# A change to a kernel

A Trainium2 kernel in raw Bass. Each change is traced through the code before it is run; then its result is given, and at the end why.

## The inputs

From the reference program:

~~~python
kernel_name = 'mk_flamingo_gated_d2_seqx_r8_5b5477'
~~~

The reference program's inputs, by name, type and shape:

~~~text
x: float32 [32, 128, 128]
ctx_1024: float32 [32, 128, 128]
mask_Bx1xSxS2_ik1: int32 [32, 1, 128, 128]
g_xattn: float32 [2]
g_ffn: float32 [2]
L0_ffn_Wg: float32 [128, 8]
L0_ffn_W1: float32 [8, 128, 512]
L0_ffn_b1: float32 [8, 512]
L0_ffn_W2: float32 [8, 512, 128]
L0_ffn_b2: float32 [8, 128]
L1_xattn_igate_w: float32 [8, 384]
L1_xattn_igate_b: float32 [8]
L1_xattn_fgate_w: float32 [8, 384]
L1_xattn_fgate_b: float32 [8]
L1_xattn_ln_scale: float32 [128]
L1_ffn_expert_tokens: float32 [8, 128]
L1_ffn_W1: float32 [8, 128, 512]
L1_ffn_b1: float32 [8, 512]
L1_ffn_W2: float32 [8, 512, 512]
L1_ffn_b2: float32 [8, 512]
L1_ffn_W3: float32 [8, 512, 128]
L1_ffn_b3: float32 [8, 128]
~~~

## The kernel

This version passes the check below. Parts that the changes do not touch are left out, as marked.

~~~python
import concourse.bass as bass
from concourse import mybir
from contextlib import ExitStack
F32 = mybir.dt.float32
F32R = mybir.dt.float32r
BF16 = mybir.dt.bfloat16
I32 = mybir.dt.int32
U32 = mybir.dt.uint32
ALU = mybir.AluOpType
ACT = mybir.ActivationFunctionType
AX = mybir.AxisListType
P = 128
B = 32
E = 8
F = 512
FC = F // P
NH0, DH0 = 16, 8
# ... lines 18 to 29 stand in the diff
def constants():
    import numpy as np
    p = np.arange(P)
    cf = np.zeros((P, CF_W), np.float32)
    cf[:, CF_ID:CF_ID + P] = np.eye(P)
# ... lines 35 to 42 stand in the diff
    cb = np.zeros((P, CB_W), np.float32)
    cb[:, CB_ID:CB_ID + P] = np.eye(P)
    cb[:, CB_UPS:CB_UPS + P] = p[:, None] < p[None, :]
    cb[:, CB_ONE:CB_ONE + P] = 1
# ... lines 47 to 52 stand in the diff
        eng.wait_ge(sem, value)
def wait_apart(eng, sem, value, fence):
    if not isinstance(value, int) or value > 0:
        eng.wait_ge(sem, value)
        fence(eng)
class Chain:
    def __init__(self, eng, sem, i, per):
        self.eng, self.sem, self.base, self.per, self.n = eng, sem, i * (per or 0), per, 0
    def __call__(self, ins, fence=None):
        self.n += 1
        ins.then_inc(self.sem, 1)
        if fence is None:
            self.eng.wait_ge(self.sem, self.base + self.n)
        else:
            wait_apart(self.eng, self.sem, self.base + self.n, fence)
    def end(self):
        assert self.per in (None, self.n), (self.n, self.per)
def skewed(eng, n, stages, unroll=2):
    leads = [lead for lead, _ in stages]
    def step(j):
        for lead, stage in stages:
            if 0 <= j + lead < n:
                stage(j + lead, (j + lead) % 2, (j + lead) // 2)
    first = 2 + max(0, -min(leads))
    first += -first % unroll
    last = n - max(0, max(leads))
    last -= (last - first) % unroll
    for j in range(-max(leads), first):
        step(j)
    with eng.Fori(first // unroll, last // unroll) as jj:
        for k in range(unroll):
            for lead, stage in stages:
                at = k + lead
                stage(unroll * jj + at, at % 2, (unroll // 2) * jj + at // 2)
    for j in range(last, n - min(leads)):
        step(j)
def build(nc, cf_d, cb_d, x_d, ctx_d, mask_d, gx_d, gf_d, wg0_d, w01_d, b01_d, w02_d, b02_d, igw_d,
          igb_d, fgw_d, fgb_d, lns_d, tok_d, w11_d, b11_d, w12_d, b12_d, w13_d, b13_d, out_d):
    def dram(name, shape, dt=F32):
        return nc.dram_tensor(name, shape, dt).ap()
# ... lines 93 to 95 left out
    keep = ExitStack()
    def sb(stack, name, shape, dt=F32):
        return stack.enter_context(nc.sbuf_tensor(name, shape, dt))
# ... lines 99 to 104 stand in the diff
    xs = sb(keep, "xs", [P, B, P])
# ... lines 106 to 112 stand in the diff
    wgate = sb(keep, "wgate", [P, 3, 2 * NH1])
    gbias = sb(keep, "gbias", [P, 2, NH1])
    lnsc = sb(keep, "lnsc", [P, P])
    topv = sb(keep, "topv", [P, B, 2])
    topi = sb(keep, "topi", [P, B, 2])
    wt = sb(keep, "wt", [P, B, 2])
    slot = sb(keep, "slot", [P, B, 2], I32)
    src = sb(keep, "src", [P, NT], I32)
# ... lines 121 to 126 left out
    def gfence(g):
        fences[1] = (fences[1] + 1) % 32
        g.tensor_tensor(junk[1][:, fences[1]:fences[1] + 1], half[:], half[:], ALU.mult)
    ident = cf[:, CF_ID:CF_ID + P]
    identb = cb[:, CB_ID:CB_ID + P]
    identb4 = identb.unsqueeze(1).broadcast_to([P, 4, P])
# ... lines 133 to 138 stand in the diff
        braw = sb(st, "braw", [P, BN // P])
# ... lines 140 to 146 stand in the diff
                sp.dma_start(cf[:], cf_d).then_inc(s_c, 16)
                sp.dma_start(cbf[:], cb_d).then_inc(s_c, 16)
                for bd, at in biases:
                    n = bd.shape[0] * bd.shape[1] // P
                    sp.dma_start(braw[:, at // P:at // P + n],
                                 bd.rearrange("e f -> (e f)").rearrange("(p c) -> p c", p=P)).then_inc(s_b, 16)
                for to, row in ((gts[:, 0:2], gx_d), (gts[:, 2:4], gf_d), (gbias[:, 0, :], igb_d),
                                (gbias[:, 1, :], fgb_d), (lnsc[:], lns_d)):
                    sp.dma_start(to, row.rearrange("(a n) -> a n", a=1).broadcast_to([P, row.shape[0]])).then_inc(s_small, 16)
                sp.dma_start(wr[0][:], wg0_d).then_inc(s_small, 16)
# ... lines 157 to 163 stand in the diff
                    sp.dma_start(bparts_d[:, at:at + n].rearrange("t (p c) -> p t c", p=P),
                                 bpart[:, :, at // P:(at + n) // P]).then_inc(s_bp, 16)
                sp.wait_ge(s_bp, 16 * len(biases))
# ... lines 167 to 173 stand in the diff
                    act.dma_start(wr[1][:], tok_d.rearrange("e d -> d e")).then_inc(s_small, 16)
                    for r in range(3):
# ... lines 176 to 178 left out
                nc.scalar.activation(gts[:], gts[:], ACT.Tanh).then_inc(s_t, 1)
            @block.gpsimd
            def _(g):
                g.memset(half[:], -0.5)
                g.memset(brow[:], 0.0).then_inc(s_z, 1)
            @block.vector
# ... lines 185 to 191 stand in the diff
                ch(v.tensor_sub(bmid[:], braw[:], bpart[:, 0, :]))
                ch(v.tensor_copy(bpart[:, 1, :], bmid[:]))
                ch.end()
                v.tensor_sub(bpart[:, 2, :], bmid[:], bpart[:, 1, :]).then_inc(s_p, 1)
                v.wait_ge(s_t, 1)
                v.tensor_scalar(lnsc[:], lnsc[:], gts[:, 1:2], None, ALU.mult)
    def router_pe_dve(st, l):
# ... lines 199 to 204 left out
        o["ps"] = ps(st, f"psR{l}")
        for n in ("xn_ready", "xn_t", "xnT_ready", "score_mm", "score_read", "rt_step"):
            o[n] = sem(st, n + str(l))
        o["stored"] = [sem(st, f"xn_stored{l}{k}") for k in range(2)]
        return o
    def pe_xnT(pe, o):
        def stage(i, k, h):
            pe.wait_ge(o["xn_ready"], i + 1)
            wait(pe, o["score_read"], i)
            nc.tensor.transpose(o["ps"][:, 0:P], o["xn"][:, k, :], ident).then_inc(o["xn_t"], 1)
        return stage
    def pe_score(pe, o, l):
        def stage(i, k, h):
            pe.wait_ge(o["xnT_ready"], i + 1)
            nc.tensor.matmul(o["ps"][:, P:P + E], o["xnT"][:, k, :], wr[l][:], start=True, stop=True).then_inc(o["score_mm"], 1)
        return stage
    def dve_xnT(v, o):
        def stage(i, k, h):
            v.wait_ge(o["xn_t"], i + 1)
            nc.vector.tensor_copy(o["xnT"][:, k, :], o["ps"][:, 0:P]).then_inc(o["xnT_ready"], 1)
        return stage
    def dve_top(v, o):
        def stage(i, k, h):
            v.wait_ge(o["score_mm"], i + 1)
            v.tensor_copy(o["sc"][:], o["ps"][:, P:P + E]).then_inc(o["score_read"], 1)
            wait_apart(v, o["score_read"], i + 1, vfence)
            ch = Chain(v, o["rt_step"], i, 4)
            ch(v.max(o["mx8"][:], o["sc"][:]), vfence)
            ch(v.max_index(o["ix8"][:], o["mx8"][:], o["sc"][:]))
            ch(v.tensor_copy(topv[:, bass.ds(i, 1), :].rearrange("p a c -> p (a c)"), o["mx8"][:, 0:2]))
            ch(v.tensor_copy(topi[:, bass.ds(i, 1), :].rearrange("p a c -> p (a c)"), o["ix8"][:, 0:2]))
            ch.end()
        return stage
    def sp_xn(sp, o, l):
        def stage(i, k, h):
# ... lines 240 to 263 stand in the diff
        mvb = sb(st, "mvb", [P, 2, 2])
# ... lines 265 to 275 stand in the diff
            @block.sync
            def _(sp):
                def load(i, k, h):
                    wait(sp, s["mask_bits"], i - 1)
# ... lines 280 to 304 stand in the diff
                                  cx[:, bass.ds(i, 1), :].rearrange("p a (h d) -> p (a h) d", d=DH0)).then_inc(s["vx_ready"], 1)
                def root1(i, k, h):
                    g.wait_ge(s["var1"], i + 1)
                    g.tensor_tensor(rs[:, k, :], mv[:, k, 1:2], half[:], ALU.pow).then_inc(s["rstd1"], 1)
# ... lines 309 to 315 stand in the diff
                def norm1(i, k, h):
                    wait(v, s["rstd1"], i - 1)
                    wait_apart(v, s_in[k], 48 * (h + 1), vfence)
                    ch = Chain(v, s["x_step"], i, 2)
                    ch(v.bn_stats(st6[:], xs[:, bass.ds(i, 1), :].rearrange("p a d -> p (a d)")), vfence)
                    ch(v.bn_aggr(mv[:, k, :], st6[:]))
                    ch.end()
                    v.tensor_scalar(mv[:, k, 1:2], mv[:, k, 1:2], LN_EPS, None, ALU.add).then_inc(s["var1"], 1)
                    wait(v, s["mask_ready"], i - 1)
                    v.tensor_scalar(nz[:, k, :], mk[:, k, :], 0.0, None, ALU.not_equal).then_inc(s["mask_bits"], 1)
                    v.wait_ge(s["mask_bits"], i + 1)
                    v.reduce_max(anyk[:, k, 0:1], nz[:, k, :], AX.X).then_inc(s["row_any"], 1)
                    v.wait_ge(s["row_any"], i + 1)
                    ch = Chain(v, s["bias_step"], i, 1)
                    ch(v.tensor_scalar(anyk[:, k, 1:2], anyk[:, k, 0:1], BIG, None, ALU.mult))
                    ch.end()
# ... lines 332 to 370 stand in the diff
                    ch(v.scalar_tensor_tensor(xv, at[:].rearrange("p h d -> p (h d)"), gts[:, 0:1], xv, ALU.mult, ALU.add), vfence)
                    ch(v.bn_stats(st6b[:], xv), vfence)
                    ch(v.bn_aggr(mvb[:, k, :], st6b[:]))
                    ch.end()
                    v.tensor_scalar(mvb[:, k, 1:2], mvb[:, k, 1:2], LN_EPS, None, ALU.add).then_inc(s["var2"], 1)
                def norm2(i, k, h):
                    v.wait_ge(s["rstd2"], i + 1)
                    wait(v, o["stored"][k], 16 * h)
# ... lines 379 to 400 stand in the diff
                def first(i, k, h):
                    pe.wait_ge(s["qk_ready"], 2 * i + 2)
                    pe.wait_ge(s["mask_ready"], i + 1)
# ... lines 404 to 447 stand in the diff
        with ExitStack() as st:
            def t(name, shape, dt=F32):
                return sb(st, f"{name}_r{l}", shape, dt)
# ... lines 451 to 458 left out
            cnt, nte, end, off = [t(n, [P, E]) for n in ("cnt", "nte", "end", "off")]
# ... lines 460 to 467 left out
            ohhi = t("ohhi", [P, H, NT], BF16)
            rhs = t("rhs", [P, H, 2, NT], BF16)
# ... lines 470 to 477 stand in the diff
                    pe.wait_ge(s_sel, 1)
                    se = sel[:].rearrange("p e t -> p (e t)")
                    nc.tensor.matmul(pp[:, 0:E * B], cb[:, CB_UPS:CB_UPS + P], se, start=True, stop=True)
                    nc.tensor.matmul(pt[:, 0:E * B], cb[:, CB_ONE:CB_ONE + P], se, start=True, stop=True).then_inc(s_pre, 1)
                    for part in range(TOPK * B // H):
                        pe.wait_ge(s_rhs, part + 1)
                        for m in range(H):
                            last = nc.tensor.matmul(pi[:, 0:2 * NT], ohlo[:, m, :], rhs[:, m].rearrange("p a j -> p (a j)"),
                                                    start=(part == 0 and m == 0), stop=(part == TOPK * B // H - 1 and m == H - 1))
                        last.then_inc(s_inv, 1)
                @block.scalar
                def _(act):
                    if l == 0:
                        act.wait_ge(s_wx, 1)
                        nc.scalar.activation(wx[:], wx[:], ACT.Exp).then_inc(s_we, 1)
                @block.vector
                def _(v):
# ... lines 495 to 541 left out
                    for part in range(TOPK * B // H):
                        ms = slice(part * H, (part + 1) * H)
                        wait(v, s_inv, part)
# ... lines 545 to 547 left out
                        ch(tt(rhs[:, :, 0, :], ohhi[:], cb[:, CB_T + part * H:CB_T + (part + 1) * H].unsqueeze(2).broadcast_to([P, H, NT]), ALU.mult))
                        ts(rhs[:, :, 1, :], ohhi[:], cf[:, CF_P:CF_P + 1], None, ALU.mult).then_inc(s_rhs, 1)
                        v.wait_ge(s_rhs, part + 1)
                    v.wait_ge(s_inv, TOPK * B // H)
                    ch(ts(srcf[:], pi[:, 0:NT], float(P), None, ALU.mult))
                    ch(tt(srcf[:], srcf[:], pi[:, NT:2 * NT], ALU.add))
                    ch(v.tensor_copy(src[:], srcf[:]))
                    ch.end()
# ... lines 556 to 562 stand in the diff
            xg = sb(st, f"xg_f{l}", [P, 2, P])
            act_in = [sb(st, f"in{n}_f{l}", [P, 2, c * P]) for n, (_, c, _, _) in enumerate(layers)]
            hid = [None] + [sb(st, f"h{n}_f{l}", [P, 2, F]) for n in range(1, L)]
            y = sb(st, f"y_f{l}", [P, 2, P])
            ptr = [ps(st, f"pt{n}_f{l}") for n in range(L)]
            pmm = [ps(st, f"pm{n}_f{l}") for n in range(L)]
# ... lines 569 to 574 stand in the diff
            s_h = [sem(st, f"hidden{n}_f{l}") for n in range(L)]
            tl = [2 * (L - 1 - n) + 1 for n in range(L)]
            ml = [2 * (L - 1 - n) for n in range(L)]
            with nc.Block() as block:
                @block.gpsimd
                def _(g):
                    def gather(i, k, h):
                        wait_apart(g, s_t[0], i - 1, gfence)
                        g.tensor_copy(ix[:, k:k + 1], src[:, bass.ds(i, 1)]).then_inc(s_ix, 1)
                        wait_apart(g, s_ix, i + 1, gfence)
# ... lines 585 to 587 left out
                def _(pe):
                    def turn(n):
                        def stage(i, k, h):
                            if n == 0:
                                pe.wait_ge(s_g[k], 16 * (h + 1))
                            else:
                                pe.wait_ge(s_h[n - 1], i + 1)
                            wait(pe, s_in[n], i)
                            a = xg[:, k, :] if n == 0 else hid[n][:, k, :]
                            for c in range(layers[n][1]):
                                last = nc.tensor.transpose(ptr[n][:, c * P:(c + 1) * P], a[:, c * P:(c + 1) * P], ident)
                            last.then_inc(s_t[n], 1)
                        return stage
                    def product(n):
                        w, chunks, cols, _ = layers[n]
                        def stage(i, k, h):
# ... lines 604 to 608 left out
                            for c in range(chunks):
                                last = nc.tensor.matmul(pmm[n][:, 0:cols], act_in[n][:, k, c * P:(c + 1) * P], w(e, c),
# ... lines 611 to 616 left out
                def _(act):
                    def hidden(n):
                        def stage(i, k, h):
                            act.wait_ge(s_m[n], i + 1)
                            wait(act, s_t[n + 1], i - 1)
                            nc.scalar.activation(hid[n + 1][:, k, :], pmm[n][:], layers[n][3]).then_inc(s_h[n], 1)
# ... lines 623 to 625 left out
                def _(v):
                    def inputs(n):
                        def stage(i, k, h):
                            v.wait_ge(s_t[n], i + 1)
                            wait(v, s_m[n], i - 1)
                            nc.vector.tensor_copy(act_in[n][:, k, :], ptr[n][:, 0:layers[n][1] * P]).then_inc(s_in[n], 1)
# ... lines 632 to 634 left out
                        wait(v, s_o[k], 16 * h)
                        nc.vector.tensor_copy(y[:, k, :], pmm[L - 1][:, 0:P]).then_inc(s_h[L - 1], 1)
# ... lines 637 to 653 stand in the diff
    w13 = wts[:, E * F:2 * E * F].rearrange("p (e c d) -> p e c d", e=E, c=FC)
    def gather_pair(g, l, ix, yg, s_ix, s_g, free, free_of):
        def stage(i, k, h):
            wait_apart(g, free, free_of(i), gfence)
            for n in range(TOPK):
                g.tensor_copy(ix[n][:, k:k + 1], slot[:, bass.ds(i, 1), n]).then_inc(s_ix, 1)
            wait_apart(g, s_ix, 2 * i + 2, gfence)
# ... lines 661 to 669 left out
    with ExitStack() as st:
# ... lines 671 to 684 left out
        with nc.Block() as block:
# ... lines 686 to 731 left out
            def _(pe):
                def turn(i, k, h):
                    pe.wait_ge(s["xn_ready"], i + 1)
                    pe.wait_ge(s_ctx, i + 1)
                    wait(pe, s["xT_ready"], i)
                    nc.tensor.transpose(pT[:, 0:P], xn[:, k, :], ident)
                    nc.tensor.transpose(pT[:, P:2 * P], cT_in[:, k, :], ident).then_inc(s["turned"], 1)
                def gate(i, k, h):
                    pe.wait_ge(s["xT_ready"], i + 1)
                    wait(pe, s["gates_read"], i)
                    for r in range(3):
                        last = nc.tensor.matmul(pG[:, 0:2 * NH1], xT[:, k, min(r, 1), :], wgate[:, r, :], start=r == 0, stop=r == 2)
# ... lines 744 to 751 left out
    with ExitStack() as st:
# ... lines 753 to 765 left out
        with nc.Block() as block:
# ... lines 767 to 803 left out
                    v.tensor_copy(to[:, :, 2, :], g4(res)).then_inc(s["parts_ready"], 1)
# ... lines 805 to 809 left out
            def _(pe):
# ... lines 811 to 819 left out
                for n, x in enumerate((parts, nparts)):
                    for g in range(B // 4):
                        last = nc.tensor.transpose(p3[n][0:96, g * P:(g + 1) * P], x[:, g].rearrange("p t c -> p (t c)"), identb)
# ... lines 823 to 825 left out
    with ExitStack() as st:
        qn = sb(st, "qn_c", [P, P])
        qx = sb(st, "qx_c", [P, 2, NH1, 64])
        kx = sb(st, "kx_c", [P, 2, NH1, 64])
        vx = sb(st, "vx_c", [P, 2, NH1, DH1 + 1])
        qT = sb(st, "qT_c", [P, 2, 4, P], F32R)
        kT = sb(st, "kT_c", [P, 2, 4, P], F32R)
        D = sb(st, "D_c", [P, 2, 2, 4 * P])
        C = sb(st, "C_c", [P, 2, 2, 4 * P])
# ... lines 835 to 842 left out
        pqk, ph = ps(st, "pqk_c"), ps(st, "ph_c")
# ... lines 844 to 848 left out
        with nc.Block() as block:
# ... lines 850 to 855 left out
            def _(g):
# ... lines 857 to 861 left out
                def keys(i, k, h):
# ... lines 863 to 867 left out
                    g.tensor_tensor(kx[:, k, :, 32:48], c(i), kx[:, k, :, 0:16], ALU.subtract).then_inc(s["kx_ready"], 1)
                def values(i, k, h):
                    wait_apart(g, s["h_done"], i - 1, gfence)
                    g.tensor_copy(vx[:, k, :, 0:DH1], c(i)).then_inc(s["vx_ready"], 1)
                def root1(i, k, h):
                    g.wait_ge(s["var1"], i + 1)
                    g.tensor_tensor(rs[:, k, :], mv[:, k, 1:2], half[:], ALU.pow).then_inc(s["rstd1"], 1)
                def root2(i, k, h):
                    g.wait_ge(s["var2"], i + 1)
                    g.tensor_tensor(rsb[:, k, :], mvb[:, k, 1:2], half[:], ALU.pow).then_inc(s["rstd2"], 1)
                skewed(g, B, [(2, keys), (0, values), (-1, root1), (-2, root2)])
            @block.vector
            def _(v):
                v.wait_ge(s["init"], 1)
                def query(i, k, h):
# ... lines 883 to 893 left out
                    v.tensor_tensor(qx[:, k, :, 16:32], q, qx[:, k, :, 0:16], ALU.subtract).then_inc(s["qx_ready"], 1)
# ... lines 895 to 925 left out
                    v.tensor_scalar(mvb[:, k, 1:2], mvb[:, k, 1:2], LN_EPS, None, ALU.add).then_inc(s["var2"], 1)
                def norm2(i, k, h):
# ... lines 928 to 934 left out
            def _(act):
                def operands(i, k, h):
                    for n, to in enumerate((qT, kT)):
                        act.wait_ge(s["qk_t"], 2 * i + n + 1)
                        wait(act, s["s_done"], 2 * i - 2)
                        nc.scalar.activation(to[:, k].rearrange("p a b -> p (a b)"), pqk[:], ACT.Copy).then_inc(s["qk_ready"], 1)
# ... lines 941 to 948 left out
            def _(pe):
                mm = nc.tensor.matmul
                h4 = lambda x: x.rearrange("p (t k) -> p t k", t=4)
                def exponents(i, k, h):
                    for r in range(2):
# ... lines 954 to 959 left out
                        for t in range(4):
                            last = mm(pd[r][:, t * P:(t + 1) * P], cb[0:96, bass.ds(CB_SEL + c0 + 2 * t, 1)].broadcast_to([96, P]),
                                      nT3[:, bass.ds(grp, 1), :].rearrange("p g s -> p (g s)"), start=False, stop=True, skip_group_check=True)
                        last.then_inc(s["d_done"], 1)
                def turn(n, i, k):
                    pe.wait_ge(s["qx_ready" if n == 0 else "kx_ready"], i + 1)
                    wait(pe, s["qk_ready"], 2 * i + n)
                    x = (qx, kx)[n]
                    for t in range(4):
                        last = nc.tensor.transpose(pqk[:, t * P:(t + 1) * P], x[:, k, 2 * t:2 * t + 2, :].rearrange("p h d -> p (h d)"), ident)
                    last.then_inc(s["qk_t"], 1)
                def scores(i, k, h):
                    pe.wait_ge(s["qk_ready"], 2 * i + 2)
                    for r in range(2):
                        wait(pe, s["C_ready"], 2 * i + r - 1)
                        rows = slice(64 * r, 64 * r + 64)
                        for t in range(4):
                            last = mm(pq[r][:, t * P:(t + 1) * P], kT[rows, k, t, :], qT[rows, k, t, :], start=True, stop=True)
                        last.then_inc(s["s_done"], 1)
                def weigh(i, k, h):
# ... lines 980 to 982 left out
                    for t in range(4):
                        for r in range(2):
                            hd = 2 * t + r
                            last = mm(ph[:, hd * (DH1 + 1):(hd + 1) * (DH1 + 1)], C[:, k, r, t * P:(t + 1) * P], vx[:, k, hd, :], start=True, stop=True)
# ... lines 987 to 995 left out
    with ExitStack() as st:
# ... lines 997 to 1000 left out
        s_ix, s_x, s_st = sem(st, "ix_ready_e"), sem(st, "x_added_e"), sem(st, "step_e")
# ... lines 1002 to 1032 left out
def kernel(**inputs):
# ... lines 1034 to 1038 left out
    cf, cb = constants()
    for name, a in [("const_f32", cf), ("const_small", cb)] + [(n, np.ascontiguousarray(inputs[n])) for n in INS]:
        arrays[f"in_{name}"] = a
        args.append(nc.dram_tensor(f"in_{name}", a.shape, mybir.dt.from_np(a.dtype), kind="ExternalInput").ap())
    args.append(nc.dram_tensor("out_0", (B, P, P), F32, kind="ExternalOutput").ap())
# ... lines 1044 to 1046 left out
~~~

## The check

Each version is built for the chip and then run in the instruction-level simulator with its race detector on. The run must end, and the outputs must be finite and agree with the reference within bounds. A version can fail by a data race, a semaphore race, a deadlock, NaN or inf, wrong values, a read of memory that it has not written, or a refusal by the build. The simulator fills memory that was never written with NaN and refuses most reads of bytes that still belong to an earlier tile.

## Change 1, to the kernel above

~~~diff
--- before.py
+++ after.py
@@ -18,12 +18,13 @@
 NH1, DH1 = 8, 16
 TOPK = 2
 NT = TOPK * B + E
+SEMS = []
 UPTO = ''
 LN_EPS = 1e-5
 NORM_EPS = 1e-6
 BIG = 1e9
-CF_ID, CF_UPI, CF_IOTA, CF_P, CF_SELM, CF_E, CF_THR, CF_J, CF_W = 0, 128, 256, 384, 385, 897, 1153, 1409, 1481
-CB_ID, CB_UPS, CB_ONE, CB_TRI, CB_SEL, CB_T, CB_W = 0, 128, 256, 384, 512, 544, 608
+CF_ID, CF_UPI, CF_IOTA, CF_P, CF_E, CF_THR, CF_J, CF_W = 0, 128, 256, 384, 385, 641, 897, 969
+CB_ID, CB_UPS, CB_ONE, CB_TRI, CB_SEL, CB_T, CB_SELM, CB_W = 0, 128, 256, 384, 512, 544, 608, 616
 BO = [0, E * F, E * F + E * P, 2 * E * F + E * P, 3 * E * F + E * P]
 BN = 3 * E * F + 2 * E * P
 BN1 = BN - BO[2]
@@ -35,8 +36,6 @@
     cf[:, CF_UPI:CF_UPI + P] = p[:, None] <= p[None, :]
     cf[:, CF_IOTA:CF_IOTA + P] = p
     cf[:, CF_P] = p
-    for t in range(4):
-        cf[(p % 32 == t) | (p % 32 == 4 + t), CF_SELM + t * P:CF_SELM + (t + 1) * P] = -1
     cf[:, CF_E:CF_E + E * B] = np.repeat(np.arange(E), B)
     cf[:, CF_THR:CF_THR + E * B] = np.tile(np.arange(B) * P, E)
     cf[:, CF_J:CF_J + NT] = np.arange(NT)
@@ -47,6 +46,7 @@
     cb[:, CB_TRI:CB_TRI + P] = np.where(p[:, None] <= p[None, :], 0, -1e30)
     cb[:, CB_SEL:CB_SEL + 32] = (p[:, None] % 32 == np.arange(32)) & (p[:, None] < 96)
     cb[:, CB_T:CB_T + TOPK * B] = np.repeat(np.arange(B), TOPK)
+    cb[:, CB_SELM:CB_SELM + 8] = -((p[:, None] % 8 == np.arange(8)) & (p[:, None] % 64 < 24)).astype(np.float32)
     return cf, cb
 def wait(eng, sem, value):
     if not isinstance(value, int) or value > 0:
@@ -99,6 +99,7 @@
     def ps(stack, name, shape=(P, 512), dt=F32):
         return stack.enter_context(nc.psum_tensor(name, list(shape), dt))
     def sem(stack, name):
+        SEMS.append(name)
         return stack.enter_context(nc.semaphore(name))
     cf = sb(keep, "cf", [P, CF_W])
     cb = sb(keep, "cb", [P, CB_W], BF16)
@@ -106,7 +107,6 @@
     cx = sb(keep, "cx", [P, B, P])
     wts = sb(keep, "wts", [P, 2 * E * F + E * FC * F])
     brow = sb(keep, "brow", [P, BN1], BF16)
-    selm = sb(keep, "selm", [P, 4, P], F32R)
     gts = sb(keep, "gts", [P, 4])
     half = sb(keep, "half", [P, 1])
     wr = [sb(keep, "wr0", [P, E]), sb(keep, "wr1", [P, E])]
@@ -133,6 +133,7 @@
     w01 = wts[:, 0:E * F].rearrange("p (e f) -> p e f", e=E)
     w02 = wts[:, E * F:2 * E * F].rearrange("p (e c d) -> p e c d", e=E, c=FC)
     w12 = wts[:, 2 * E * F:].rearrange("p (e c f) -> p e c f", e=E, c=FC)
+    s_w = sem(keep, "weights_in")
     biases = [(b01_d, 0), (b02_d, BO[1]), (b11_d, BO[2]), (b12_d, BO[3]), (b13_d, BO[4])]
     with ExitStack() as st:
         cbf = sb(st, "cbf", [P, CB_W])
@@ -140,7 +141,7 @@
         bmid = sb(st, "bmid", [P, BN // P])
         bpart = sb(st, "bpart", [P, 3, BN // P], BF16)
         s_c, s_small, s_b, s_bp, s_br = [sem(st, n) for n in ("const_in", "small_in", "bias_in", "bias_out", "bias_rows")]
-        s_ch, s_z, s_p, s_t, s_w = [sem(st, n) for n in ("dve_step", "rows_zero", "parts_ready", "tanh_done", "weights_in")]
+        s_ch, s_z, s_p, s_t = [sem(st, n) for n in ("dve_step", "rows_zero", "parts_ready", "tanh_done")]
         with nc.Block() as block:
             @block.sync
             def _(sp):
@@ -157,7 +158,6 @@
                 sp.dma_start(w01, w01_d.rearrange("e d f -> d e f")).then_inc(s_w, 16)
                 for e in range(E):
                     sp.dma_start(w02[:, e], w02_d[e].rearrange("(c p) d -> p c d", p=P)).then_inc(s_w, 16)
-                    sp.dma_start(w12[:, e], w12_d[e].rearrange("(c p) f -> p c f", p=P)).then_inc(s_w, 16)
                 sp.wait_ge(s_p, 1)
                 for bd, at in biases:
                     n = bd.shape[0] * bd.shape[1]
@@ -167,7 +167,6 @@
                 sp.wait_ge(s_z, 1)
                 sp.dma_start(brow[0:3, 0:BO[2]], bparts_d[:, 0:BO[2]]).then_inc(s_br, 16)
                 sp.wait_ge(s_br, 16)
-                sp.wait_ge(s_w, 16 * (1 + 2 * E))
             @block.scalar
             def _(act):
                 with nc.allow_non_contiguous_dma(reason="small weights, transposed on the way in"):
@@ -185,7 +184,6 @@
             def _(v):
                 v.wait_ge(s_c, 32)
                 v.tensor_copy(cb[:], cbf[:])
-                v.tensor_copy(selm[:].rearrange("p a b -> p (a b)"), cf[:, CF_SELM:CF_SELM + 4 * P])
                 v.wait_ge(s_b, 16 * len(biases))
                 ch = Chain(v, s_ch, 0, 3)
                 ch(v.tensor_copy(bpart[:, 0, :], braw[:]))
@@ -240,24 +238,35 @@
             sp.wait_ge(o["xn_ready"], i + 1)
             sp.dma_start(xn_d[l][bass.ts(i, P), :], o["xn"][:, k, :]).then_inc(o["stored"][k], 16)
         return stage
+    HR = 64
+    def head_of(g, t):
+        return 2 * (4 * (g // 2) + t) + g % 2
     with ExitStack() as st:
+        free_at = [2 * E * F]
+        def scratch(words):
+            free_at[0] += words
+            return wts[:, free_at[0] - words:free_at[0]]
         mk = sb(st, "mk", [P, 2, P], I32)
         nz = sb(st, "nz", [P, 2, P])
         anyk = sb(st, "anyk", [P, 2, 2])
-        mb = sb(st, "mb", [P, 2, P], BF16)
+        mb = scratch(B * P // 2).bitcast(BF16).rearrange("p (b k) -> p b k", b=B)
         st6 = sb(st, "st6", [P, 6])
         mv = sb(st, "mv", [P, 2, 2])
         rs = sb(st, "rs", [P, 2, 1])
         qn = sb(st, "qn", [P, P])
-        qx = sb(st, "qx", [P, 2, NH0, 32])
-        kx = sb(st, "kx", [P, 2, NH0, 32])
-        vx = sb(st, "vx", [P, 2, NH0, DH0 + 1])
-        qT = sb(st, "qT", [P, 2, 4, P], F32R)
-        kT = sb(st, "kT", [P, 2, 4, P], F32R)
-        pr = sb(st, "pr", [P, 2, 4, 4 * P])
-        mx = sb(st, "mx", [P, 4, 4])
-        m2 = sb(st, "m2", [P, 4, 32])
-        mT = sb(st, "mT", [P, 2, P], F32R)
+        qr = sb(st, "qr", [P, P])
+        kr = sb(st, "kr", [P, P])
+        qx = sb(st, "qx", [P, 2, NH0, HR], BF16)
+        kx = sb(st, "kx", [P, 2, NH0, HR], BF16)
+        vx = scratch(2 * NH0 * 32).rearrange("p (k h d) -> p k h d", k=2, h=NH0)
+        qT = sb(st, "qT", [P, 2, 8, P], BF16)
+        kT = sb(st, "kT", [P, 2, 8, P], BF16)
+        pr = scratch(2 * 4 * 4 * P).rearrange("p (k g n) -> p k g n", k=2, g=4)
+        mx = sb(st, "mx", [P, 2, 8])
+        mr = sb(st, "mr", [P, 2, 8])
+        m3 = sb(st, "m3", [P, 2, HR], BF16)
+        mT = sb(st, "mT", [P, 2, P], BF16)
+        ao = scratch(2 * 4 * P).rearrange("p (k n) -> p k n", k=2)
         rd = sb(st, "rd", [P, NH0])
         at = sb(st, "at", [P, NH0, DH0])
         st6b = sb(st, "st6b", [P, 6])
@@ -265,11 +274,11 @@
         rsb = sb(st, "rsb", [P, 2, 1])
         p1 = [ps(st, f"p1{k}") for k in range(2)]
         p2 = [ps(st, f"p2{k}") for k in range(2)]
-        pqk, po, pm = ps(st, "pqk"), ps(st, "po"), ps(st, "pm")
+        pqk, po, pv = ps(st, "pqk", (P, 8 * P), BF16), ps(st, "po"), ps(st, "pv")
         o = router_pe_dve(st, 0)
         names = ("mask_bits", "mask_ready", "row_any", "bias_step", "kx_ready", "vx_ready", "var1", "rstd1", "q_step", "qx_ready",
                  "qk_t", "qk_ready", "s1_done", "max_done", "m_step", "m_ready", "m_t", "mT_ready", "s2_done", "exp_done",
-                 "av_done", "o_read", "o_step", "var2", "rstd2", "pool_step", "init_done", "x_step")
+                 "av_done", "ao_ready", "out_t", "o_read", "o_step", "var2", "rstd2", "pool_step", "init_done", "x_step")
         s = {n: sem(st, n + "A") for n in names}
         s_in = [sem(st, f"tile_in{k}") for k in range(2)]
         with nc.Block() as block:
@@ -280,25 +289,31 @@
                     sp.dma_start(xs[:, bass.ds(i, 1), :], x_d[bass.ds(i, 1), :, :].rearrange("a s d -> s a d")).then_inc(s_in[k], 16)
                     sp.dma_start(cx[:, bass.ds(i, 1), :], ctx_d[bass.ds(i, 1), :, :].rearrange("a s d -> s a d")).then_inc(s_in[k], 16)
                     sp.dma_start(mk[:, k, :], mask_d[bass.ds(i, 1), :, :, :].rearrange("a b q k -> (a b q) k")).then_inc(s_in[k], 16)
-                skewed(sp, B, [(4, load), (-2, sp_xn(sp, o, 0))])
+                skewed(sp, B, [(5, load), (-4, sp_xn(sp, o, 0))])
                 for k in range(2):
                     sp.wait_ge(o["stored"][k], 16 * B // 2)
+                sp.wait_ge(s_w, 16 * (1 + E))
             @block.gpsimd
             def _(g):
+                g.memset(kx[:], 0.0)
                 g.memset(qx[:], 0.0)
-                g.memset(kx[:], 0.0)
-                g.memset(m2[:], 0.0)
-                g.memset(vx[:], 1.0).then_inc(s["init_done"], 1)
+                g.memset(m3[:], 0.0)
+                g.memset(vx[:, :, :, DH0 + 1:], 0.0)
+                g.memset(vx[:, :, :, DH0:DH0 + 1], 1.0).then_inc(s["init_done"], 1)
                 g.wait_ge(s["init_done"], 1)
                 def keys(i, k, h):
                     wait(g, s["qk_t"], 2 * i - 2)
                     wait_apart(g, s_in[k], 48 * (h + 1), gfence)
                     c = cx[:, bass.ds(i, 1), :].rearrange("p a (h d) -> p (a h) d", d=DH0)
-                    ch = Chain(g, s["pool_step"], i, 1)
-                    ch(g.tensor_copy(kx[:, k, :, 0:8].bitcast(F32R), c), gfence)
-                    ch.end()
-                    g.tensor_copy(kx[:, k, :, 8:16].bitcast(F32R), c)
-                    g.tensor_tensor(kx[:, k, :, 16:24], c, kx[:, k, :, 0:8], ALU.subtract).then_inc(s["kx_ready"], 1)
+                    r = kr[:].rearrange("p (h d) -> p h d", d=DH0)
+                    ch = Chain(g, s["pool_step"], i, 4)
+                    ch(g.tensor_copy(kx[:, k, :, 0:8], c), gfence)
+                    ch(g.tensor_tensor(r, c, kx[:, k, :, 0:8], ALU.subtract), gfence)
+                    ch(g.tensor_copy(kx[:, k, :, 8:16], r))
+                    ch(g.tensor_tensor(kx[:, k, :, 16:24], r, kx[:, k, :, 8:16], ALU.subtract), gfence)
+                    ch.end()
+                    g.tensor_copy(kx[:, k, :, 24:40], kx[:, k, :, 0:16])
+                    g.tensor_copy(kx[:, k, :, 40:48], kx[:, k, :, 0:8]).then_inc(s["kx_ready"], 1)
                 def values(i, k, h):
                     wait_apart(g, s["av_done"], i - 1, gfence)
                     g.tensor_copy(vx[:, k, :, 0:DH0],
@@ -309,7 +324,7 @@
                 def root2(i, k, h):
                     g.wait_ge(s["var2"], i + 1)
                     g.tensor_tensor(rsb[:, k, :], mvb[:, k, 1:2], half[:], ALU.pow).then_inc(s["rstd2"], 1)
-                skewed(g, B, [(2, keys), (0, values), (-1, root2), (3, root1)])
+                skewed(g, B, [(2, keys), (-1, values), (-4, root2), (3, root1)])
             @block.vector
             def _(v):
                 v.wait_ge(s["init_done"], 1)
@@ -332,39 +347,44 @@
                 def query(i, k, h):
                     v.wait_ge(s["rstd1"], i + 1)
                     wait(v, s["qk_t"], 2 * i - 2)
-                    wait(v, s["s2_done"], 4 * i - 4)
-                    v.tensor_scalar(mb[:, k, :], nz[:, k, :], 1.0, anyk[:, k, 1:2], ALU.subtract, ALU.mult).then_inc(s["mask_ready"], 1)
-                    ch = Chain(v, s["q_step"], i, 3)
+                    v.tensor_scalar(mb[:, bass.ds(i, 1), :].rearrange("p a k -> p (a k)"), nz[:, k, :], 1.0, anyk[:, k, 1:2],
+                                    ALU.subtract, ALU.mult).then_inc(s["mask_ready"], 1)
+                    ch = Chain(v, s["q_step"], i, 5)
                     ch(v.tensor_tensor(rs[:, k, :], rs[:, k, :], anyk[:, k, 0:1], ALU.mult))
                     ch(v.tensor_scalar(qn[:], xs[:, bass.ds(i, 1), :].rearrange("p a d -> p (a d)"), mv[:, k, 0:1], rs[:, k, :],
                                        ALU.subtract, ALU.mult))
                     q = qn[:].rearrange("p (h d) -> p h d", d=DH0)
-                    ch(v.tensor_copy(qx[:, k, :, 0:8].bitcast(F32R), q))
-                    ch.end()
-                    v.tensor_copy(qx[:, k, :, 16:24].bitcast(F32R), q)
-                    v.tensor_tensor(qx[:, k, :, 8:16], q, qx[:, k, :, 0:8], ALU.subtract).then_inc(s["qx_ready"], 1)
+                    r = qr[:].rearrange("p (h d) -> p h d", d=DH0)
+                    ch(v.tensor_copy(qx[:, k, :, 0:24].rearrange("p h (n d) -> p h n d", n=3), q.unsqueeze(2).broadcast_to([P, NH0, 3, DH0])))
+                    ch(v.tensor_tensor(r, q, qx[:, k, :, 0:8], ALU.subtract))
+                    ch(v.tensor_copy(qx[:, k, :, 24:40].rearrange("p h (n d) -> p h n d", n=2), r.unsqueeze(2).broadcast_to([P, NH0, 2, DH0])))
+                    ch.end()
+                    v.tensor_tensor(qx[:, k, :, 40:48], r, qx[:, k, :, 24:32], ALU.subtract).then_inc(s["qx_ready"], 1)
                 def maxima(i, k, h):
                     for g in range(4):
                         v.wait_ge(s["s1_done"], 4 * i + g + 1)
                         if g == 0:
                             wait(v, s["m_ready"], i)
-                        v.reduce_max(mx[:, g, :], p1[g % 2][:].rearrange("p (t k) -> p t k", t=4), AX.X).then_inc(s["max_done"], 1)
+                        v.reduce_max(mx[:, g % 2, 4 * (g // 2):4 * (g // 2) + 4], p1[g % 2][:].rearrange("p (t k) -> p t k", t=4), AX.X).then_inc(s["max_done"], 1)
+                def max_parts(i, k, h):
                     v.wait_ge(s["max_done"], 4 * i + 4)
                     wait(v, s["m_t"], i)
-                    ch = Chain(v, s["m_step"], i, 1)
-                    ch(v.tensor_copy(m2[:, :, 0:4].bitcast(F32R), mx[:]))
-                    ch.end()
-                    v.tensor_tensor(m2[:, :, 4:8], mx[:], m2[:, :, 0:4], ALU.subtract).then_inc(s["m_ready"], 1)
-                def max_rows(i, k, h):
-                    v.wait_ge(s["m_t"], i + 1)
-                    wait(v, s["s2_done"], 4 * i - 4)
-                    v.tensor_copy(mT[:, k, :], pm[:, 0:P]).then_inc(s["mT_ready"], 1)
+                    ch = Chain(v, s["m_step"], i, 3)
+                    ch(v.tensor_copy(m3[:, :, 0:8], mx[:]))
+                    ch(v.tensor_tensor(mr[:], mx[:], m3[:, :, 0:8], ALU.subtract))
+                    ch(v.tensor_copy(m3[:, :, 8:16], mr[:]))
+                    ch.end()
+                    v.tensor_tensor(m3[:, :, 16:24], mr[:], m3[:, :, 8:16], ALU.subtract).then_inc(s["m_ready"], 1)
                 def attended(i, k, h):
-                    v.wait_ge(s["av_done"], i + 1)
-                    ov = po[:, 0:NH0 * (DH0 + 1)].rearrange("p (h d) -> p h d", d=DH0 + 1)
+                    v.wait_ge(s["out_t"], i + 1)
+                    ov = pv[:].rearrange("p (n d) -> p n d", d=32)
                     ch = Chain(v, s["o_step"], i, 4)
                     ch(v.reciprocal(rd[:], ov[:, :, DH0]))
-                    v.tensor_tensor(at[:], ov[:, :, 0:DH0], rd[:].unsqueeze(2).broadcast_to([P, NH0, DH0]), ALU.mult).then_inc(s["o_read"], 1)
+                    for a in range(2):
+                        last = v.tensor_tensor(at[:].rearrange("p (a t b) d -> p a b t d", a=2, b=2)[:, a],
+                                               ov[:, 8 * a:8 * a + 8, 0:DH0].rearrange("p (b t) d -> p b t d", b=2),
+                                               rd[:, 8 * a:8 * a + 8].rearrange("p (b t) -> p b t", b=2).unsqueeze(3).broadcast_to([P, 2, 4, DH0]), ALU.mult)
+                    last.then_inc(s["o_read"], 1)
                     wait(v, s["rstd2"], i - 1)
                     v.wait_ge(s["o_read"], i + 1)
                     xv = xs[:, bass.ds(i, 1), :].rearrange("p a d -> p (a d)")
@@ -379,22 +399,30 @@
                     wait(v, o["xn_t"], i - 1)
                     v.tensor_scalar(o["xn"][:, k, :], xs[:, bass.ds(i, 1), :].rearrange("p a d -> p (a d)"), mvb[:, k, 0:1],
                                     rsb[:, k, :], ALU.subtract, ALU.mult).then_inc(o["xn_ready"], 1)
-                skewed(v, B, [(0, maxima), (-4, dve_top(v, o)), (0, max_rows), (3, norm1), (2, query),
-                              (-1, attended), (-2, norm2), (-3, dve_xnT(v, o))])
+                skewed(v, B, [(0, maxima), (0, max_parts), (2, query), (-4, norm2), (-6, dve_top(v, o)), (-5, dve_xnT(v, o)),
+                              (3, norm1), (-3, attended)])
             @block.scalar
             def _(act):
-                def operands(i, k, h):
-                    for n, to in enumerate((qT, kT)):
-                        act.wait_ge(s["qk_t"], 2 * i + n + 1)
-                        wait(act, s["s2_done"], 4 * i - 4)
-                        nc.scalar.activation(to[:, k].rearrange("p a b -> p (a b)"), pqk[:], ACT.Copy).then_inc(s["qk_ready"], 1)
+                def operand(n, i, k):
+                    act.wait_ge(s["qk_t"], 2 * i + n + 1)
+                    wait(act, s["s2_done"], 4 * i - 4)
+                    nc.scalar.activation((qT, kT)[n][:, k].rearrange("p a b -> p (a b)"), pqk[:], ACT.Copy).then_inc(s["qk_ready"], 1)
+                def max_rows(i, k, h):
+                    act.wait_ge(s["m_t"], i + 1)
+                    wait(act, s["s2_done"], 4 * i - 4)
+                    nc.scalar.activation(mT[:, k, :], pqk[:, 0:P], ACT.Copy).then_inc(s["mT_ready"], 1)
                 def exps(i, k, h):
                     for g in range(4):
                         act.wait_ge(s["s2_done"], 4 * i + g + 1)
                         if g == 0:
                             wait(act, s["av_done"], i - 1)
                         nc.scalar.activation(pr[:, k, g, :], p2[g % 2][:], ACT.Exp, scale=float(DH0) ** -0.5).then_inc(s["exp_done"], 1)
-                skewed(act, B, [(1, operands), (0, exps)])
+                def weighted(i, k, h):
+                    act.wait_ge(s["av_done"], i + 1)
+                    wait(act, s["out_t"], i - 1)
+                    nc.scalar.activation(ao[:, k, :], po[:], ACT.Copy).then_inc(s["ao_ready"], 1)
+                skewed(act, B, [(-1, max_rows), (-1, exps), (1, lambda i, k, h: operand(0, i, k)), (-2, weighted),
+                                (1, lambda i, k, h: operand(1, i, k))])
             @block.tensor
             def _(pe):
                 mm = nc.tensor.matmul
@@ -404,44 +432,56 @@
                     for g in range(4):
                         wait(pe, s["max_done"], 4 * i + g - 1)
                         mm(p1[g % 2][:].rearrange("p (t k) -> p t k", t=4), identb,
-                           mb[:, k, :].unsqueeze(1).broadcast_to([P, 4, P]), start=True, stop=True)
+                           mb[:, bass.ds(i, 1), :].broadcast_to([P, 4, P]), start=True, stop=True)
+                        rows = slice(HR * (g % 2), HR * (g % 2) + HR)
                         for t in range(4):
-                            last = mm(p1[g % 2][:, t * P:(t + 1) * P], qT[32 * g:32 * g + 32, k, t, :],
-                                      kT[32 * g:32 * g + 32, k, t, :], start=False, stop=True, skip_group_check=True)
+                            last = mm(p1[g % 2][:, t * P:(t + 1) * P], qT[rows, k, 4 * (g // 2) + t, :],
+                                      kT[rows, k, 4 * (g // 2) + t, :], start=False, stop=True, skip_group_check=True)
                         last.then_inc(s["s1_done"], 1)
                 def turn(n, i, k):
                     pe.wait_ge(s["qx_ready" if n == 0 else "kx_ready"], i + 1)
                     wait(pe, s["qk_ready"], 2 * i + n)
+                    if n == 0:
+                        wait(pe, s["mT_ready"], i - 1)
                     x = (qx, kx)[n]
-                    for t in range(4):
-                        last = nc.tensor.transpose(pqk[:, t * P:(t + 1) * P], x[:, k, 4 * t:4 * t + 4, :].rearrange("p h d -> p (h d)"), ident)
+                    for t in range(8):
+                        last = nc.tensor.transpose(pqk[:, t * P:(t + 1) * P], x[:, k, 2 * t:2 * t + 2, :].rearrange("p h d -> p (h d)"), identb)
                     last.then_inc(s["qk_t"], 1)
                 def turn_m(i, k, h):
                     pe.wait_ge(s["m_ready"], i + 1)
-                    wait(pe, s["mT_ready"], i)
-                    nc.tensor.transpose(pm[:, 0:P], m2[:].rearrange("p g t -> p (g t)"), ident).then_inc(s["m_t"], 1)
+                    pe.wait_ge(s["qk_ready"], min(2 * i + 4, 2 * B) if isinstance(i, int) else 2 * i + 4)
+                    nc.tensor.transpose(pqk[:, 0:P], m3[:].rearrange("p g t -> p (g t)"), identb).then_inc(s["m_t"], 1)
                 def second(i, k, h):
                     pe.wait_ge(s["mT_ready"], i + 1)
                     for g in range(4):
                         wait(pe, s["exp_done"], 4 * i + g - 1)
-                        mm(p2[g % 2][:].rearrange("p (t k) -> p t k", t=4), mb[:, k, :], identb4, start=True, stop=True)
-                        rows = slice(32 * g, 32 * g + 32)
+                        mm(p2[g % 2][:].rearrange("p (t k) -> p t k", t=4), mb[:, bass.ds(i, 1), :].rearrange("p a k -> p (a k)"),
+                           identb4, start=True, stop=True)
+                        rows = slice(HR * (g % 2), HR * (g % 2) + HR)
                         for t in range(4):
                             to = p2[g % 2][:, t * P:(t + 1) * P]
-                            mm(to, kT[rows, k, t, :], qT[rows, k, t, :], start=False, stop=False, skip_group_check=True)
-                            last = mm(to, selm[rows, t, :], mT[rows, k, :], start=False, stop=True, skip_group_check=True)
+                            j = 4 * (g // 2) + t
+                            mm(to, kT[rows, k, j, :], qT[rows, k, j, :], start=False, stop=False, skip_group_check=True)
+                            last = mm(to, cb[rows, CB_SELM + j:CB_SELM + j + 1].broadcast_to([HR, P]), mT[rows, k, :],
+                                      start=False, stop=True, skip_group_check=True)
                         last.then_inc(s["s2_done"], 1)
                 def weigh(i, k, h):
                     pe.wait_ge(s["exp_done"], 4 * i + 4)
                     pe.wait_ge(s["vx_ready"], i + 1)
+                    wait(pe, s["ao_ready"], i)
+                    for g in range(4):
+                        for t in range(4):
+                            last = mm(po[32 * t:32 * t + 32, g * P:(g + 1) * P], vx[:, k, head_of(g, t), :],
+                                      pr[:, k, g, t * P:(t + 1) * P], start=True, stop=True)
+                    last.then_inc(s["av_done"], 1)
+                def turn_out(i, k, h):
+                    pe.wait_ge(s["ao_ready"], i + 1)
                     wait(pe, s["o_read"], i)
-                    for t in range(4):
-                        for g in range(4):
-                            hd = 4 * t + g
-                            last = mm(po[:, hd * 9:hd * 9 + 9], pr[:, k, g, t * P:(t + 1) * P], vx[:, k, hd, :], start=True, stop=True)
-                    last.then_inc(s["av_done"], 1)
-                skewed(pe, B, [(0, first), (1, lambda i, k, h: turn(0, i, k)), (-4, pe_score(pe, o, 0)), (-1, weigh),
-                               (1, lambda i, k, h: turn(1, i, k)), (-3, pe_xnT(pe, o)), (0, turn_m), (0, second)])
+                    for g in range(4):
+                        last = nc.tensor.transpose(pv[:, g * P:(g + 1) * P], ao[:, k, g * P:(g + 1) * P], ident)
+                    last.then_inc(s["out_t"], 1)
+                skewed(pe, B, [(-1, turn_m), (-6, pe_score(pe, o, 0)), (0, first), (-3, turn_out), (-1, second),
+                               (1, lambda i, k, h: turn(0, i, k)), (-5, pe_xnT(pe, o)), (-2, weigh), (1, lambda i, k, h: turn(1, i, k))])
     if UPTO == "A":
         return keep
     def route(l):
@@ -470,8 +510,10 @@
             srcf = t("srcf", [P, NT])
             wx = t("wx", [P, B])
             pp, pt, pi = [ps(st, f"{n}_r{l}") for n in ("pp", "pt", "pi")]
-            s_st, s_sel, s_pre, s_rhs, s_inv, s_wx, s_we = [sem(st, f"{n}_r{l}") for n in
-                ("route_step", "sel_ready", "prefix_done", "lists_ready", "inverse_done", "gap_ready", "gap_exp")]
+            s_st, s_sel, s_pre, s_rhs, s_inv = [sem(st, f"{n}_r{l}") for n in
+                ("route_step", "sel_ready", "prefix_done", "lists_ready", "inverse_done")]
+            if l == 0:
+                s_wx, s_we = sem(st, "gap_ready"), sem(st, "gap_exp")
             with nc.Block() as block:
                 @block.tensor
                 def _(pe):
@@ -556,7 +598,7 @@
     route(0)
     if UPTO == "R":
         return keep
-    def experts(l, layers, bofs):
+    def experts(l, layers, bofs, loads=()):
         L = len(layers)
         with ExitStack() as st:
             ix = sb(st, f"ix_f{l}", [P, 2], I32)
@@ -569,6 +611,7 @@
             s_g = [sem(st, f"gathered{k}_f{l}") for k in range(2)]
             s_o = [sem(st, f"stored{k}_f{l}") for k in range(2)]
             s_ix = sem(st, f"index_ready_f{l}")
+            s_ld = sem(st, f"loaded_f{l}") if loads else None
             s_t = [sem(st, f"turned{n}_f{l}") for n in range(L)]
             s_in = [sem(st, f"input_ready{n}_f{l}") for n in range(L)]
             s_m = [sem(st, f"product{n}_f{l}") for n in range(L)]
@@ -637,17 +680,22 @@
                     skewed(v, NT, [(0, result)] + [(tl[n], inputs(n)) for n in range(L)])
                 @block.sync
                 def _(sp):
+                    for to, frm in loads:
+                        sp.dma_start(to, frm).then_inc(s_ld, 16)
                     def store(i, k, h):
                         sp.wait_ge(s_h[L - 1], i + 1)
                         sp.dma_start(ys_d[l][bass.ts(i, P), :], y[:, k, :]).then_inc(s_o[k], 16)
                     skewed(sp, NT, [(0, store)])
                     for k in range(2):
                         sp.wait_ge(s_o[k], 16 * NT // 2)
+                    if loads:
+                        sp.wait_ge(s_ld, 16 * len(loads))
     def expert(w):
         if len(w.shape) == 3:
             return lambda e, c: w[:, bass.ds(e, 1), :].rearrange("p a f -> p (a f)")
         return lambda e, c: w[:, bass.ds(e, 1), c, :].rearrange("p a f -> p (a f)")
-    experts(0, [(expert(w01), 1, F, ACT.Relu), (expert(w02), FC, P, None)], BO[:2])
+    experts(0, [(expert(w01), 1, F, ACT.Relu), (expert(w02), FC, P, None)], BO[:2],
+            [(w12[:, e], w12_d[e].rearrange("(c p) f -> p c f", p=P)) for e in range(E)])
     if UPTO == "F":
         return keep
     w11 = wts[:, 0:E * F].rearrange("p (e f) -> p e f", e=E)
~~~

### Trace

1. Hunks in order.
- Constants: CF_SELM leaves `cf` (width 969); CB_SELM, 8 columns, joins `cb` (616). `SEMS` records names.
- Setup: `selm` goes, `s_w` moves to `keep`, and the w12 loads and the setup wait on `s_w` go.
- Section A buffers: `mb`, `vx`, `pr`, `ao` become views of `wts`. `qx`, `kx`, `qT`, `kT`, `m3`, `mT` are bf16; `qr`, `kr`, `mr` are new. `pqk` is bf16, `pm` goes, `pv` comes.
- Section A engines: new splits, new stages `max_parts`, `max_rows` on scalar, `weighted`, `turn_out`, and some new leads on every engine.
- Route: `s_wx`, `s_we` only for l == 0.
- Experts: `loads` and `s_ld` bring w12 in.

2. Constants. CF_E 385, +256 = 641, +256 = 897, +72 = 969. These agree. In `-((...) & (...)).astype(np.float32)` the minus applies to the float array, so no boolean negation occurs. Column j holds -1 at rows with p%8 == j and p%64 < 24.

3. Does the scratch overlap live weights? It starts at 2*E*F = 8192: `mb` 2048, `vx` 1024, `pr` 4096, `ao` 1024, ending at 16384. w01 and w02 lie in 0:8192, and w12 in 8192:24576. Their DMAs, still in flight during A, touch other words. `sp.wait_ge(s_w, 16 * (1 + E))` = 144 matches 1+8 DMAs, and its full count is waited before A's block ends. w12 is loaded in experts(0), after A and route, with `s_ld` waited to 128. Closed. SBUF use in A falls.

4. Are all scratch bytes written before a read? `vx` columns 9: are zeroed, column 8 is set to 1, and 0:8 come from `values`. `mb` row i comes from `query(i)`, and `first(i)` waits `mask_ready` i+1. `pr` is written whole by `exps`. `ao` copies all 128 rows of `po`, which the four `po[32 * t:32 * t + 32, ...]` outputs cover for each g. `m3` and `qx`/`kx` columns 48:64 keep their memset zeros. Closed.

5. PSUM banks: p1 two, p2 two, `pqk` 1024 x 2 bytes = one bank, `po`, `pv`, and psR make 8. They fit. The bf16 transposes write bf16, 128 elements from even starts, which the Trainium skill describes as landing at their own addresses.

6. Products. q columns are q0 q0 q0 q1 q1 q2; k columns are k0 k1 k2 k0 k1 k0. The sum is q0(k0+k1+k2)+q1(k0+k1)+q2k0, sound at fp32 level. Transpose t takes heads 2t, 2t+1, so rows 64*(g%2), index 4*(g//2)+t give head 2*(4*(g//2)+t)+g%2, which is `head_of`. The maximum goes to `mx[:, g % 2, 4 * (g // 2)+t]`; after the transpose its three parts sit at rows 64*(g%2)+j, +8, +16, which column j selects with -1. Correct.

7. Output order. `pv` column 128g+32t+d gives n = 4g+t = 8a+4b+t with a = g//2, b = g%2. The head is 8a+2t+b, matching `"p (a t b) d -> p a b t d"`. `rd` uses the same n. Operands have three free dims. Only `ov` is in PSUM, so the rule of one PSUM input holds.

8. Chain counts. keys: four `ch`, per 4. query: five, per 5. max_parts: three, per 3. attended: reciprocal plus three below, per 4. The last instruction of each group reads only values whose chain increment was awaited: `qx` 40:48 reads r and 24:32, awaited at steps 4 and 5; the `kx` copies read 0:16, awaited. Are the fences in keys placed as before? Each gpsimd `tensor_copy` after a wait has `gfence`; the one unfenced `ch` precedes a `tensor_tensor`, as in root1. `kr` is rewritten only after the fourth step of the previous trip.

9. Sharing of `pqk` among q, k and m. At step j, `turn_m(j-1)` waits `qk_ready` 2j+2, both operands of tile j copied. `turn(0, j+1)` waits `qk_ready` 2j+2 and `mT_ready` j, the copy of m for j-1. `turn(1, j+1)` waits 2j+3. First trips: turn(0,0) and turn(0,1) need no m copy, and turn_m(0) first runs at step 1. Last: turn_m(31) waits min(66, 64) = 64. In the Fori body j ends at 29, so i = 28 waits 60. No collision.

10. Deadlock test, general step j.
- PE: turn_m(j-1) needs max_parts(j-1) (vector j-1) and operand1(j) (scalar j-1). score(j-6) needs xnT(j-6), vector j-1. first(j) needs query(j), vector j-2. turn_out(j-3) needs weighted(j-3), scalar j-1, and attended(j-4), vector j-1.
- second(j-1) needs max_rows(j-1), the first item of scalar step j, which needs turn_m(j-1) and, from PE step j-2, second(j-3). exps(j-1) interleaves with second(j-1) through two banks.
- turn0(j+1), then xnT(j-5) needs `score_read` j-5 from dve_top(j-6) in vector step j. Before it stand maxima(j), max_parts(j), query(j+2) with `qk_t` 2j+2 (PE j-1), and norm2(j-4) needing root2(j-4) at gpsimd step j. That step's keys(j+2) waits `qk_t` 2j+2 and values(j-1) waits `av_done` j-2; both are PE step j-1. No cycle.
- weigh(j-2) needs exps(j-2), values(j-2), weighted(j-3), all of step j-1. operand0(j+1) waits `s2_done` 4j, met by second(j-1), earlier on PE. turn1(j+1) needs keys(j+1), gpsimd step j-1, and operand0(j+1), ahead of weighted on scalar.
- sync: load(j+5) waits `mask_bits` j+4 from norm1(j+3), vector j; the vector needs load(j+3), sync step j-2. Closed.

11. Reuse of double buffers. qT/kT: `s2_done` 4i-4 means second(i-2) ended. mT: same wait. pr: `av_done` i-1. ao: `out_t` i-1. vx: `av_done` i-1. po: `ao_ready` i. pv: `o_read` i, on the last of three in-order vector reads. m3: `m_t` i; mx: `m_ready` i. nz: `mask_ready` i-1. mvb: `rstd2` i-1, and norm2(i-2) stands earlier on the vector queue, with awaited `o_step` increments between. xnT[k]: dve_top(i-1) precedes dve_xnT(i). mb needs none, having 32 rows.

12. Row tiles: g%2 picks both the bank and rows 0:64 or 64:128, so one bank never sees two disjoint row tiles. `weigh` uses column tiles in different quadrants of `po`, which the Trainium skill's PSUM page permits, and each product opens and closes by itself, so cleared bits do no harm.

13. Left open: whether `.bitcast(BF16)` of an fp32 slice scales its strides, and whether route's vector code touches `s_wx` only for l == 0 (lines left out; the scalar side is guarded). `wts[:, ...]` of 2048 words gives 4096 bf16 elements, matching 32 x 128, so the shape fits.

14. No fault was found. The riskiest new access is the third use of `pqk`; `wait(pe, s["mT_ready"], i - 1)` with the `qk_ready` wait in `turn_m` closes it. The remaining risk is a builder refusal over the bitcast view or the column-offset fp32 matmul. The forecast is a pass.

Verdict before the run: it passes the check (chance of passing: 80 in 100).

### Result

The version passed the check.

## Why change 1 passed

A near version read memory that it had not written, or went out of bounds:

~~~text
RuntimeError: Attempt to read data for sbuf tensor wts (id: 10) accessed memory that's uninitialized
~~~

From that version to this one (the hunks that bear on the fault; 4 others are left out):

~~~diff
--- before.py
+++ after.py
@@ -595,5 +599,5 @@
     if UPTO == "R":
         return keep
-    def experts(l, layers, bofs):
+    def experts(l, layers, bofs, loads=()):
         L = len(layers)
         with ExitStack() as st:
@@ -608,4 +612,5 @@
             s_o = [sem(st, f"stored{k}_f{l}") for k in range(2)]
             s_ix = sem(st, f"index_ready_f{l}")
+            s_ld = sem(st, f"loaded_f{l}") if loads else None
             s_t = [sem(st, f"turned{n}_f{l}") for n in range(L)]
             s_in = [sem(st, f"input_ready{n}_f{l}") for n in range(L)]
@@ -676,4 +681,6 @@
                 @block.sync
                 def _(sp):
+                    for to, frm in loads:
+                        sp.dma_start(to, frm).then_inc(s_ld, 16)
                     def store(i, k, h):
                         sp.wait_ge(s_h[L - 1], i + 1)
@@ -682,9 +689,12 @@
                     for k in range(2):
                         sp.wait_ge(s_o[k], 16 * NT // 2)
+                    if loads:
+                        sp.wait_ge(s_ld, 16 * len(loads))
     def expert(w):
         if len(w.shape) == 3:
             return lambda e, c: w[:, bass.ds(e, 1), :].rearrange("p a f -> p (a f)")
         return lambda e, c: w[:, bass.ds(e, 1), c, :].rearrange("p a f -> p (a f)")
-    experts(0, [(expert(w01), 1, F, ACT.Relu), (expert(w02), FC, P, None)], BO[:2])
+    experts(0, [(expert(w01), 1, F, ACT.Relu), (expert(w02), FC, P, None)], BO[:2],
+            [(w12[:, e], w12_d[e].rearrange("(c p) f -> p c f", p=P)) for e in range(E)])
     if UPTO == "F":
         return keep
~~~

The easiest place to break is w12's home. `free_at = [2 * E * F]` puts `mb`, `vx`, `pr` and `ao` on words 8192 to 16384 of `wts`, and `w12 = wts[:, 2 * E * F:]` owns 8192 to 24576. So the change drops w12's setup load, and it must come back after section A and before the later expert pass. `experts(0, ...)` does that: its `loads` list issues eight DMAs into `w12[:, e]`, and `sp.wait_ge(s_ld, 16 * len(loads))` waits for 128 before the block ends.

The near version has no `loads`, `s_ld` or DMA loop. Its message names `wts` as read while uninitialized. The message gives no instruction. The reader is likely the later product over w12, whose call is in left-out lines. Each expert takes 2048 words, so experts 0 to 3 would find section A's leftovers and experts 4 to 7 (16384 to 24576) words that no printed line writes. The four other hunks that differ are not printed; in the printed ones the DMA loop is the only line that writes `wts`.

The rule comes from the check and the message: bytes must be written before they are read.

On a chip. No chip run of this version is shown, and a pass in the simulator leaves that open.

The trace in hindsight. The forecast was right. Step 3 decided it: the scratch sum 2048+1024+4096+1024 ends at 16384, w12 is reloaded in `experts(0)` and `s_ld` is waited to 128. It did not say that words 16384 to 24576 would otherwise never be written, which is the near version's failure. Recounted: the PE loop covers steps 8 to 29, so `turn_m` waits for 60 at tile 28 and `min(66, 64)` = 64 at tile 31; the banks are 2+2+1+1+1+1 = 8. Step 13 left two doubts, the strides of `.bitcast(BF16)` and the left-out route lines; the run settles both for the build and simulator. Step 14's worry over a refusal is settled too.

To carry over. When a resident weight buffer is lent out as scratch and its early load is removed, find the load that refills it after the scratch's last use and the full-count wait before its first reader, and check that the load covers the whole weight, including the part the scratch never touched.
